# A change to a kernel

A Trainium2 kernel in raw Bass. Each change is traced through the code before it is run; then its result is given, and at the end why.

## The inputs

The reference program's inputs, by name, type and shape:

~~~text
x: float32 [8, 64, 256, 256]
L0_conv_mlp1_w: float32 [192, 64]
L0_conv_mlp1_b: float32 [192]
L0_conv_mlp2_w: float32 [64, 64]
L0_conv_mlp2_b: float32 [64]
L0_conv_sa1_w: float32 [64, 64]
L0_conv_sa2_w: float32 [128, 64]
L0_conv_bn_gamma: float32 [64]
L0_conv_bn_beta: float32 [64]
L1_conv_w1_real: float32 [64, 64, 32, 32]
L1_conv_w1_imag: float32 [64, 64, 32, 32]
L1_conv_w2_real: float32 [64, 64, 32, 32]
L1_conv_w2_imag: float32 [64, 64, 32, 32]
~~~

## The kernel

This version passes the check below. Parts that the changes do not touch are left out, as marked.

~~~python
from contextlib import ExitStack
import concourse.bass as bass
from concourse import mybir
import numpy as np
F32 = mybir.dt.float32
ACT = mybir.ActivationFunctionType
ALU = mybir.AluOpType
AX_X = mybir.AxisListType.X
P = 128
B, C, H, W = 8, 64, 256, 256
M1, M2 = 32, 32
NPIX = H * W
EPS = 1e-5
HALF = H // 2
NS = 4
DIRS = ((0, 1, 2, 3), (2, 3, 0, 1))
TR = 16
NT = H // TR
NQ = B // 2
SP_ = 8
SC = SP_ * W
LAYOUT = ((0, 0, 2), (1, 0, 1), (0, 1, 0), (1, 1, 3))
# ... lines 23 to 28 stand in the diff
OFF = {}
def constants():
    parts = []
    def put(name, a):
        a = np.asarray(a, np.float64)
        full = np.zeros((P, a.shape[1]))
        full[: a.shape[0]] = a
        OFF[name] = (sum(q.shape[1] for q in parts), a.shape[1])
# ... lines 37 to 47 left out
            dmask[branch * C + q * 16: branch * C + (q + 1) * 16, DIRS[branch][q]] = 1
    put("dmask", dmask)
    spread = np.stack([1.0 * (p[:, None] == d * C + c[None, :]) for d in range(2)], 1)
    put("spread", spread.reshape(P, -1))
    both = np.stack([0.5 * ((p[:, None] // C == d) & (c[:, None] // 2 == c[None, :] // 2)) for d in range(2)], 1)
    put("both", both.reshape(P, -1))
    put("sign", np.stack([np.where(p < C, 1.0, -1.0)] * 2, 1))
# ... lines 55 to 66 stand in the diff
    cc, ss = np.cos(a), np.sin(a)
    fc = np.concatenate([cc, -ss, cc, -ss], 1)
    fs = np.concatenate([-ss, -cc, ss, cc], 1)
    fcol = np.stack([fc, fs], 1).reshape(2, P, 2, 4 * M2).transpose(1, 0, 2, 3)
    put("fcol", fcol.reshape(P, -1))
    kx = np.concatenate([np.arange(M1), np.arange(-M1, 0)])
    ar = th * np.outer(kx, row)
# ... lines 74 to 80 left out
def program(nc, x, w1m, b1m, w2m, b2m, sa1, sa2, gamma, beta, wr1, wi1, wr2, wi2, const, out):
    top = ExitStack()
    with top:
        def sem(name):
            return top.enter_context(nc.semaphore(name))
        x1 = nc.dram_tensor("x1_scratch", (NQ, H, 2, C, W), F32, kind="Internal").ap()
        xd = nc.dram_tensor("modes_in", (P, B, 2, KX, M2), F32, kind="Internal").ap()
        yd = nc.dram_tensor("modes_out", (2 * B, KX, M2, C), F32, kind="Internal").ap()
        xd_part = xd.rearrange("(c a) b r k m -> a c b r k m", a=2)
        x_bc = x.rearrange("b c h w -> (b c) (h w)")
        x_rows = x.rearrange("b c h w -> (b c) h w")
        x1_rows = x1.rearrange("q h e c w -> h q e (c w)")
        out_rows = out.rearrange("b c h w -> h (b c) w")
        psum = top.enter_context(nc.psum_tensor("psum", [P, 4096], F32))
        def bank(n, cols=512, parts=P, first=0):
            return psum[first:first + parts, n * 512:n * 512 + cols]
        def sb(ctx, name, shape):
            return ctx.enter_context(nc.sbuf_tensor(name, shape, F32))
        def table(ctx, names):
            t = sb(ctx, "tab_" + "_".join(names), [P, sum(OFF[n][1] for n in names)])
            at, got = 0, {}
            for n in names:
                o, k = OFF[n]
                got[n] = (t[:, at:at + k], const[:, o:o + k])
                at += k
            return got
# ... lines 107 to 114 stand in the diff
            NX = 4
            XT = [sb(ph, f"stat_x{i}", [P, TR * W]) for i in range(NX)]
            stats = sb(ph, "stats", [P, NQ * NT * 8 * 6])
            raw = sb(ph, "raw", [P, NQ, 6])
            st = sb(ph, "st", [P, 6, B])
            ecol = sb(ph, "ecol", [P, NQ * NT * 2])
            erow = sb(ph, "erow", [P, NQ * 2])
            junk = sb(ph, "junk", [P, W])
            names = ["ident", "group", "chan", "halfones", "ones", "dmask", "spread", "npix"]
            T = table(ph, names)
            ident, group, chan, halfones, ones, dmask, spread, npix = (T[n][0] for n in names)
# ... lines 126 to 140 left out
            at = sb(ph, "at", [C, B])
# ... lines 142 to 154 left out
                def _(sp):
                    with sp.Fori(0, NQ) as q:
                        for t in range(NT):
                            sp.wait_ge(stat_dve, q * NT + t + 1)
                            sp.wait_ge(stat_act, q * NT + t + 1)
                            sp.dma_start(XT[t % NX][:, :],
                                         x_bc[bass.ds(q * P, P), t * TR * W:(t + 1) * TR * W]
                                         ).then_inc(s_x[t % NX], 16)
                @block.gpsimd
                def _(pool):
                    for n in names:
                        pool.dma_start(T[n][0], T[n][1]).then_inc(weights, 16)
                    for j in range(2):
                        pool.dma_start(w1d[:, j, :], w1m[0:P, :]).then_inc(weights, 16)
                        pool.dma_start(w2d[:, j, :], w2m).then_inc(weights, 16)
                        for n, v in enumerate((b2m, gamma, beta)):
                            pool.dma_start(vec[j * C:(j + 1) * C, n:n + 1],
                                           v.rearrange("(p a) -> p a", a=1)).then_inc(weights, 16)
                    pool.dma_start(sa1s[:, :], sa1).then_inc(weights, 16)
                    pool.dma_start(sa2s[:, :], sa2).then_inc(weights, 16)
                    pool.dma_start(b1c[:, :], b1m[0:P].rearrange("(p a) -> p a", a=1)).then_inc(weights, 16)
                    pool.dma_start(b1r[:, :], b1m[0:P].rearrange("(a p) -> a p", a=1)).then_inc(weights, 16)
                    pool.wait_ge(weights, 16 * (len(names) + 14))
# ... lines 178 to 200 left out
                def _(dve):
                    dve.sem_inc(stat_dve, NX)
                    for b in range(NQ):
                        for t in range(NT):
                            dve.wait_ge(s_x[t % NX], b * (NT // NX * 16) + (t // NX + 1) * 16)
                            for q in range(8):
                                at = (b * NT + t) * 48 + q * 6
                                last = nc.vector.bn_stats(stats[:, at:at + 6], XT[t % NX][:, q * 512:(q + 1) * 512])
                            last.then_inc(stat_dve, 1)
                        dve.wait_ge(stat_dve, NX + (b + 1) * NT)
                        nc.vector.bn_aggr(raw[:, b, 0:2], stats[:, b * NT * 48:(b + 1) * NT * 48])
                    dve.wait_ge(edge_order, NQ * (NT * 2 + 2) + 1)
                    nc.vector.reduce_sum(raw[:, :, 2:4],
                                         ecol[:, :].rearrange("p (b t e) -> p b e t", t=NT, e=2), axis=AX_X)
                    nc.vector.tensor_copy(raw[:, :, 4:6], erow[:, :].rearrange("p (b e) -> p b e", e=2))
# ... lines 216 to 229 left out
            with nc.Block() as block:
# ... lines 231 to 286 left out
                def _(act):
                    act.wait_ge(prep, at_("std"))
                    act.activation(sm[:, 5, :], sm[:, 4, :], ACT.Sqrt).then_inc(prep, 1)
                    act.wait_ge(prep, at_("bstd"))
                    act.activation(col[:, 3:4], col[:, 2:3], ACT.Sqrt).then_inc(prep, 1)
                    act.wait_ge(prep, at_("gelu"))
                    act.activation(gt[:, :], bank(2, B, C), ACT.Gelu).then_inc(prep, 1)
                    act.wait_ge(prep, at_("exps"))
                    act.activation(soft[:, 3:5, :], soft[:, 1:3, :], ACT.Exp).then_inc(prep, 1)
                @block.vector
                def _(dve):
# ... lines 298 to 409 left out
                    v.tensor_tensor(mb[:, :, :], bart[:, :].unsqueeze(2).to_broadcast([P, B, NS]),
                                    dmask.unsqueeze(1).to_broadcast([P, B, NS]), ALU.mult).then_inc(prep, 1)
                    dve.wait_ge(prep, at_("w2s"))
                    v.tensor_tensor(w2s[:, :, :], bank(2).rearrange('p (b c) -> p b c', b=B),
                                    w2t[:, 0, :].unsqueeze(1).to_broadcast([P, B, C]), ALU.mult).then_inc(prep, 1)
                    dve.wait_ge(prep, at_("cb"))
                    v.tensor_scalar(sm[:, 15, :], bank(3, B), vec[:, 0:1], None, ALU.add).then_inc(prep, 1)
                    dve.wait_ge(prep, at_("cbr"))
                    v.tensor_tensor(params[:, 0:B, 3], sm[:, 15, :], r, ALU.mult).then_inc(prep, 1)
                    dve.wait_ge(prep, at_("rhs"))
                    for b in range(B):
                        last = v.tensor_tensor(rhs[:, b, :, :], w2s[:, b, :].unsqueeze(1).to_broadcast([P, NS, C]),
                                               mb[:, b, :].unsqueeze(2).to_broadcast([P, NS, C]), ALU.mult)
                    last.then_inc(prep, 1)
# ... lines 424 to 430 left out
        ph = ExitStack()
        with ph:
            NU, NV = 6, 4
            OWN = SP_ + 2
            TAPS = SP_ + 1
            U = [sb(ph, f"mix_u{i}", [P, OWN * PITCH]) for i in range(NU)]
            V = [sb(ph, f"mix_v{i}", [P, TAPS * PITCH]) for i in range(NV)]
            XC = [sb(ph, f"centred{i}", [P, SC]) for i in range(4)]
            G = [sb(ph, f"gated{i}", [P, SC]) for i in range(4)]
            one = sb(ph, "one", [P, OWN, 2])
            wcur = [sb(ph, f"wcur{i}", [P, 2, P]) for i in range(2)]
            pcur = [sb(ph, f"pcur{i}", [P, 6]) for i in range(2)]
            loaded = [sem(f"mix_loaded{i}") for i in range(NU)]
# ... lines 444 to 450 stand in the diff
            SHIFT = PITCH + 1
            x1_out = x1.rearrange("q h e c w -> q (e c) h w")
            def rows_of(t):
                return t[:, :].rearrange("p (r w) -> p r w", w=PITCH)
            def loads_of(n):
                return 2 if n % NB in (0, NB - 1) else 1
            def loaded_by(n):
                return 16 * sum(loads_of(m) for m in range(n % NU, n + 1, NU))
            with nc.Block() as block:
                @block.sync
                def _(sp):
                    for n in range(NI):
                        q, t = n // NB, n % NB
                        pair, u = slice(q * P, (q + 1) * P), rows_of(U[n % NU])
                        if n >= NU:
                            sp.wait_ge(conv_done, n - NU + 1)
                        r0 = t * SP_ - 1
                        lo, hi = max(r0, 0), min(r0 + OWN, H)
                        sp.dma_start(u[:, lo - r0:hi - r0, 1:W + 1],
                                     x_rows[pair, lo:hi, :]).then_inc(loaded[n % NU], 16)
                        if t == 0:
                            sp.dma_start(u[:, 0:1, 1:W + 1], x_rows[pair, 0:1, :]).then_inc(loaded[n % NU], 16)
                        if t == NB - 1:
                            sp.dma_start(u[:, OWN - 1:OWN, 1:W + 1], x_rows[pair, H - 1:H, :]
                                         ).then_inc(loaded[n % NU], 16)
                    for k in range(4):
                        sp.wait_ge(stored[k], NI // 4 * 16)
                @block.gpsimd
                def _(pool):
                    nc.gpsimd.memset(one[:, :, :], 1.0).then_inc(one_set, 1)
                    pool.wait_ge(one_set, 1)
                    def pad(n):
                        pool.wait_ge(loaded[n % NU], loaded_by(n))
# ... lines 484 to 488 left out
                    def up(n):
                        pool.wait_ge(padded, min(n + 2, NI))
                        if n >= NV:
                            pool.wait_ge(conv_done, n - NV + 1)
                        k = TAPS * PITCH - 1
                        nc.gpsimd.tensor_copy(V[n % NV][C:P, 0:k], U[n % NU][C:P, SHIFT:SHIFT + k]).then_inc(up_done, 1)
# ... lines 495 to 500 left out
                def _(pe):
                    for n in range(NI):
                        j, k = n // NB % 2, n % 2
                        if n % NB == 0:
                            pe.wait_ge(batch_ready, n // NB + 1)
# ... lines 506 to 509 left out
                        for m in range(2):
                            for q in range(4):
                                for e in range(2):
                                    r0 = 1 - m + q * 2
                                    last = nc.tensor.matmul(bank(k * 4 + q, 512, C, e * C),
# ... lines 515 to 517 left out
                        last.then_inc(conv_done, 1)
                @block.scalar
                def _(act):
                    def low(n):
                        act.wait_ge(padded, n + 1)
                        if n >= NV:
# ... lines 524 to 529 stand in the diff
                            act.wait_ge(batch_ready, n // NB + 1)
                        act.wait_ge(xc_done, n + 1)
                        if n >= 4:
                            act.wait_ge(stored[n % 4], n // 4 * 16)
                        nc.scalar.activation(G[n % 4][:, :], XC[n % 4][:, :], ACT.Sigmoid,
                                             bias=pcur[j][:, 1:2], scale=pcur[j][:, 0:1]).then_inc(sig_done, 1)
                    def store(n):
                        q, y0 = n // NB, n % NB * SP_
# ... lines 538 to 547 stand in the diff
                        if n >= 1:
# ... lines 549 to 560 stand in the diff
                        for e in range(2):
                            h = slice(e * C, (e + 1) * C)
                            b = q * 2 + e
                            nc.vector.tensor_copy(wcur[j][:, e, :], wall[:, b, :])
# ... lines 565 to 578 stand in the diff
                        dve.wait_ge(up_done, n + 1)
                        k = TAPS * PITCH - 1
                        nc.vector.tensor_copy(U[n % NU][C:P, 0:k], U[n % NU][0:C, SHIFT:SHIFT + k]).then_inc(doubled, 1)
# ... lines 582 to 588 stand in the diff
                        dve.wait_ge(conv_done, n + 1)
                        dve.wait_ge(sig_done, n + 1)
                        nc.vector.scalar_tensor_tensor(out=G[n % 4][:, :], in0=psum[:, k * SC:(k + 1) * SC],
# ... lines 592 to 598 stand in the diff
                                                       scalar=1.0, in1=XC[n % 4][:, :],
                                                       op0=ALU.add, op1=ALU.mult,
                                                       accum_out=sums[:, n:n + 1]).then_inc(o_done, 1)
# ... lines 602 to 764 stand in the diff
                    got = []
                    for par in range(2):
                        k = 8 * m + par
                        got.append((par, 0, 4, 0, k))
                        if k == 0:
                            got.append((par, 1, 3, 1, 31 + 2))
                        else:
                            got.append((par, 0, 4, 1, 31 + k))
                    return got
                def col_views(m, par, first, count, sign, pos):
                    src = psum[par * C:(par + 1) * C, (4 + m % 4) * 512:(5 + m % 4) * 512] \
                        .rearrange("p (s g r k) -> p s g r k", s=4, g=2, r=2)[:, first:first + count, sign, :, :]
                    dst = XB[:, 0:2, pos:pos + 2 * count - 1:2, :].rearrange("p r s k -> p s r k")
# ... lines 778 to 832 stand in the diff
                            dst, src = col_views(m, par, slot, count, sign, pos)
                            last = nc.vector.tensor_scalar(dst, src, ncur[par * C:(par + 1) * C, 0:1], None, ALU.mult)
                        last.then_inc(col_dve, 1)
                    def finish(c):
                        dve.wait_ge(col_act, (c + 1) * len(ON_ACT))
                        dve.wait_ge(col_dve, (c + 1) * len(ON_DVE))
# ... lines 839 to 884 stand in the diff
            XF = 2 * CG * W
            wide = sb(ph, "weights_or_rows", [P, 2 * C * MC])
            mid = sb(ph, "modes_or_terms", [P, 2 * 2 * B * MC])
            low = sb(ph, "mixed_or_halves", [P, 2 * M2 * C])
            WT = [wide[:, i * C * MC:(i + 1) * C * MC].rearrange("p (o m) -> p o m", o=C) for i in range(2)]
            XM = [mid[:, i * 2 * B * MC:(i + 1) * 2 * B * MC].rearrange("p (b m) -> p b m", m=MC) for i in range(2)]
            YS = [low[:, i * M2 * C:(i + 1) * M2 * C] for i in range(2)]
            w_loaded = [sem(f"mode_loaded{i}") for i in range(2)]
            y_stored = [sem(f"mode_stored{i}") for i in range(2)]
            mixed, out_act, out_dve, zero = sem("mode_mixed"), sem("mode_out_act"), sem("mode_out_dve"), sem("mode_zero")
# ... lines 895 to 897 left out
            T = table(ph, ["irow", "icol", "sign"])
            irow, icol, sign = (T[n][0] for n in ("irow", "icol", "sign"))
            NX = NG
            XW = x1_kept + [wide[:, i * XF:(i + 1) * XF].rearrange("p (a c w) -> p a c w", a=2, c=CG)
# ... lines 902 to 906 left out
            TS = [sb(ph, f"inv_t{i}", [P, W]) for i in range(2)]
            tab, y_loaded = sem("inv_tables"), sem("inv_y_loaded")
            loaded = [sem(f"inv_loaded{i}") for i in range(NX)]
            stored = [sem(f"inv_stored{i}") for i in range(NX)]
            x_free = sem("inv_x_free")
            y_mean, y_ready, row_done, row_out, col_done, added = (
                sem("inv_" + n) for n in ("y_mean", "y", "row", "row_out", "col", "added"))
# ... lines 914 to 989 left out
                        def rows(n):
                            j, o = n // NR, group_at(n % NR // 4) + n % 4 * 2
                            if n % NR == 0:
                                pe.wait_ge(y_ready, i * 2 + j + 2)
                            pe.wait_ge(row_out, i * (2 * NR) + n + 1)
                            nc.tensor.matmul(bank(6 + n % 2, W),
                                             YY[j][:, o:o + 2, :, :].rearrange("p o r k -> p (o r k)"),
                                             irow, start=True, stop=True).then_inc(row_done, 1)
# ... lines 998 to 1119 left out
~~~

## The check

Each version is built for the chip and then run in the instruction-level simulator with its race detector on. The run must end, and the outputs must be finite and agree with the reference within bounds. A version can fail by a data race, a semaphore race, a deadlock, NaN or inf, wrong values, a read of memory that it has not written, or a refusal by the build. The simulator fills memory that was never written with NaN and refuses most reads of bytes that still belong to an earlier tile. The race detector takes semaphore waits and drains, with what follows from them, as order. Queue order serves between TensorE's matmuls and transposes, except in the row-tile case below; on another engine it does not order a compute instruction's write after an earlier compute instruction's read, whatever the distance. It also counts as data races, when nothing orders them, two engines on one PSUM bank and 32-partition quadrant, reads included; two matmuls from different row tiles of one tiling mode into one bank and quadrant; and two Pool instructions in which different Q7 cores both read or both write the same 16 partitions, the cores being counted from each operand's start partition. A wait on an engine's compute instruction covers its earlier compute instructions. Most reads of SBUF or PSUM bytes last written under another tensor's name are refused, padding included.

## Change 1, to the kernel above

~~~diff
--- before.py
+++ after.py
@@ -23,6 +23,7 @@
 PITCH = W + 2
 NM = M1 + 1
 NP = (NM + 1) // 2
+NM2 = 2 * NP
 KX = 2 * M1
 CG = 8
 NG = C // CG
@@ -55,12 +56,11 @@
     put("npix", np.full((1, B), float(NPIX)))
     th = 2 * np.pi / H
     row = np.arange(H)
-    frow = np.zeros((P, 2, C))
-    for par in range(2):
-        k = np.arange(par, NM, 2)
-        a = th * np.outer(np.arange(P), k)
-        frow[:, par, :len(k)] = np.cos(a)
-        frow[:, par, NP:NP + len(k)] = np.sin(a)
+    frow = np.zeros((P, 2, P))
+    for half in range(2):
+        a = th * np.outer(np.arange(P) + half * P, np.arange(NM))
+        frow[:, half, :NM] = np.cos(a)
+        frow[:, half, NM2:NM2 + NM] = np.sin(a)
     put("frow", frow.reshape(P, -1))
     col = np.arange(W)
     a = 2 * np.pi / W * np.outer(col, np.arange(M2))
@@ -107,8 +107,6 @@
         params = sb(top, "params", [P, B, 4])
         wall = sb(top, "wall", [P, B, P])
         sums = sb(top, "sums", [P, B * NT])
-        sqs = sb(top, "sqs", [P, B * NT])
-        norm2 = sb(top, "norm2", [P, 2, B])
         mrow = sb(top, "mrow", [1, B * C])
         ph = ExitStack()
         with ph:
@@ -444,7 +442,7 @@
             stored = [sem(f"mix_stored{i}") for i in range(4)]
             one_set, batch_ready = sem("mix_one_set"), sem("mix_batch_ready")
             padded, low_done, up_done, doubled = (sem("mix_" + n) for n in ("padded", "v_low", "v_up", "doubled"))
-            xc_done, sig_done, conv_done, sq_done = (sem("mix_" + n) for n in ("xc", "sig", "conv", "sq"))
+            xc_done, sig_done, conv_done = (sem("mix_" + n) for n in ("xc", "sig", "conv"))
             h_done, o_done = sem("mix_h"), sem("mix_o")
             NB = H // SP_
             NI = NQ * NB
@@ -524,6 +522,16 @@
                             act.wait_ge(conv_done, n - NV + 1)
                         k = TAPS * PITCH
                         nc.scalar.activation(V[n % NV][0:C, 0:k], U[n % NU][C:P, 0:k], ACT.Copy).then_inc(low_done, 1)
+                    def centre(n):
+                        j = n // NB % 2
+                        if n % NB == 0:
+                            act.wait_ge(batch_ready, n // NB + 1)
+                        act.wait_ge(loaded[n % NU], loaded_by(n))
+                        if n >= 4:
+                            act.wait_ge(o_done, n - 3)
+                        nc.scalar.activation(XC[n % 4][:, :].rearrange("p (r w) -> p r w", w=W),
+                                             rows_of(U[n % NU])[:, 1:SP_ + 1, 1:W + 1],
+                                             ACT.Identity, bias=pcur[j][:, 4:5]).then_inc(xc_done, 1)
                     def gate(n):
                         j = n // NB % 2
                         if n % NB == 0:
@@ -538,10 +546,8 @@
                         act.wait_ge(o_done, n + 1)
                         act.dma_start(x1_out[q:q + 1, :, y0:y0 + SP_, :].rearrange("b p r w -> (b p) r w"),
                                       G[n % 4][:, :].rearrange("p (r w) -> p r w", w=W)).then_inc(stored[n % 4], 16)
-                    def square(n):
-                        nc.scalar.activation(XC[n % 4][:, :], G[n % 4][:, :], ACT.Square,
-                                             accum_out=sqs[:, n:n + 1]).then_inc(sq_done, 1)
                     for n in range(3):
+                        centre(n)
                         low(n)
                     gate(0)
                     for n in range(NI):
@@ -549,12 +555,10 @@
                             store(n - 1)
                         if n + 1 < NI:
                             gate(n + 1)
-                        if n >= 1:
-                            square(n - 1)
                         if n + 3 < NI:
+                            centre(n + 3)
                             low(n + 3)
                     store(NI - 1)
-                    square(NI - 1)
                 @block.vector
                 def _(dve):
                     def take(q, j):
@@ -565,14 +569,6 @@
                             nc.vector.tensor_copy(pcur[j][h, 0:4], params[h, b, :])
                             last = nc.vector.tensor_scalar(pcur[j][h, 4:5], params[h, b, 2:3], -1.0, None, ALU.mult)
                         last.then_inc(batch_ready, 1)
-                    def centre(n):
-                        j = n // NB % 2
-                        dve.wait_ge(loaded[n % NU], loaded_by(n))
-                        if n >= 4:
-                            dve.wait_ge(sq_done, n - 3)
-                        nc.vector.tensor_scalar(XC[n % 4][:, :].rearrange("p (r w) -> p r w", w=W),
-                                                rows_of(U[n % NU])[:, 1:SP_ + 1, 1:W + 1],
-                                                pcur[j][:, 4:5], None, ALU.add).then_inc(xc_done, 1)
                     def double(n):
                         dve.wait_ge(xc_done, n + 1)
                         dve.wait_ge(low_done, n + 1)
@@ -582,7 +578,6 @@
                     take(0, 0)
                     dve.wait_ge(batch_ready, 1)
                     for n in range(2):
-                        centre(n)
                         double(n)
                     for n in range(NI):
                         q, j, k = n // NB, n // NB % 2, n % 2
@@ -592,7 +587,6 @@
                                                        scalar=pcur[j][:, 3:4], in1=G[n % 4][:, :],
                                                        op0=ALU.add, op1=ALU.mult).then_inc(h_done, 1)
                         if n + 2 < NI:
-                            centre(n + 2)
                             double(n + 2)
                         dve.wait_ge(h_done, n + 1)
                         nc.vector.scalar_tensor_tensor(out=G[n % 4][:, :], in0=G[n % 4][:, :],
@@ -602,163 +596,118 @@
                         if n % NB == NB // 2 and q + 1 < NQ:
                             take(q + 1, 1 - j)
                             dve.wait_ge(batch_ready, q + 2)
-        ph = ExitStack()
-        with ph:
-            T = table(ph, ["both", "ident"])
-            sv = sb(ph, "norm2_values", [P, 10, B])
-            n2_tab, n2 = sem("norm2_table"), sem("norm2_steps")
-            with nc.Block() as block:
-                @block.sync
-                def _(sp):
-                    for n in ("both", "ident"):
-                        sp.dma_start(*T[n]).then_inc(n2_tab, 16)
-                @block.tensor
-                def _(pe):
-                    pe.wait_ge(n2_tab, 32)
-                    for b in range(B):
-                        nc.tensor.matmul(psum[0:1, 512 + b * C:512 + (b + 1) * C], params[0:C, b, 2:3],
-                                         T["ident"][0][0:C, 0:C], start=True, stop=True)
-                    pe.wait_ge(n2, 2)
-                    for d in range(2):
-                        last = nc.tensor.matmul(psum[:, d * 1024:d * 1024 + 2 * NQ], T["both"][0][:, d * P:(d + 1) * P],
-                                                sv[:, 2, :], start=True, stop=True)
-                    last.then_inc(n2, 1)
-                @block.scalar
-                def _(act):
-                    act.wait_ge(n2, 6)
-                    nc.scalar.activation(sv[:, 7, :], sv[:, 6, :], ACT.Sqrt).then_inc(n2, 1)
-                @block.vector
-                def _(dve):
-                    v = nc.vector
-                    inv = 1.0 / NPIX
-                    v.reduce_sum(sv[:, 0, 0:NQ], sums[:, :].rearrange("p (q n) -> p q n", q=NQ), axis=AX_X)
-                    v.reduce_sum(sv[:, 0, NQ:B], sqs[:, :].rearrange("p (q n) -> p q n", q=NQ), axis=AX_X).then_inc(n2, 1)
-                    dve.wait_ge(n2, 1)
-                    v.tensor_scalar(sv[:, 2, :], sv[:, 0, :], inv, None, ALU.mult).then_inc(n2, 1)
-                    dve.wait_ge(n2, 3)
-                    for d in range(2):
-                        v.tensor_copy(sv[:, 4, d::2], psum[:, d * 1024:d * 1024 + NQ])
-                        v.tensor_copy(sv[:, 8, d::2], psum[:, d * 1024 + NQ:d * 1024 + 2 * NQ])
-                    v.tensor_scalar(mrow[:, :], bank(1, B * C, 1), float(NPIX), None, ALU.mult).then_inc(n2, 1)
-                    dve.wait_ge(n2, 4)
-                    v.tensor_tensor(sv[:, 5, :], sv[:, 4, :], sv[:, 4, :], ALU.mult).then_inc(n2, 1)
-                    dve.wait_ge(n2, 5)
-                    v.scalar_tensor_tensor(out=sv[:, 6, :], in0=sv[:, 8, :], scalar=EPS, in1=sv[:, 5, :],
-                                           op0=ALU.add, op1=ALU.subtract).then_inc(n2, 1)
-                    dve.wait_ge(n2, 7)
-                    v.reciprocal(norm2[:, 0, :], sv[:, 7, :]).then_inc(n2, 1)
-                    dve.wait_ge(n2, 8)
-                    v.scalar_tensor_tensor(out=norm2[:, 1, :], in0=sv[:, 4, :], scalar=-float(NPIX),
-                                           in1=norm2[:, 0, :], op0=ALU.mult, op1=ALU.mult)
         KEPT = 1
         x1_kept = [sb(top, f"x1_tile{i}", [P, 2, CG, W]) for i in range(KEPT)]
         ph = ExitStack()
         with ph:
-            T = table(ph, ["ident", "frow", "fcol"])
-            ident = T["ident"][0]
+            T = table(ph, ["frow", "fcol", "both", "ident"])
             frow = T["frow"][0].rearrange("p (a m) -> p a m", a=2)
             fcol = T["fcol"][0].rearrange("p (a k m) -> p a k m", a=2, k=2)
+            both, ident = T["both"][0], T["ident"][0]
             NX = 4
             XW = [sb(ph, f"fwd_x{i}", [P, 2, CG, W]) for i in range(NX - KEPT)] + x1_kept
-            ED = [[sb(ph, f"fwd_{n}{i}", [P, CG, W]) for n in ("sum", "diff")] for i in range(2)]
-            RS = [sb(ph, f"fwd_rows{i}", [P, 512]) for i in range(2)]
             A = [sb(ph, f"fwd_cols{i}", [P, 2, 4 * NP, C]) for i in range(2)]
             XB = sb(ph, "fwd_modes", [C, 3, KX, M2])
+            junk = [sb(ph, f"fwd_junk{i}", [P, 2, 2 * W]) for i in range(2)]
+            part = [sb(ph, f"fwd_part{i}", [P, C // 2]) for i in range(2)]
+            wide = sb(ph, "fwd_wide", [P, 2, C // 2, 2])
+            onecol = sb(ph, "fwd_ones", [P, 1])
+            sv = sb(ph, "norm2_values", [P, 6, B])
+            vcur = sb(ph, "norm2_now", [P, 2])
             ncur = sb(ph, "ncur", [P, 2])
             tab, loaded = sem("fwd_tables"), [sem(f"fwd_loaded{i}") for i in range(NX)]
-            sum_done, diff_done = sem("fwd_sum"), sem("fwd_diff")
-            row_done, row_out, tr_done, tr_out = (sem("fwd_" + n) for n in ("row", "row_out", "tr", "tr_out"))
+            row_done, row_out, sq_done = sem("fwd_row"), sem("fwd_row_out"), sem("fwd_squares")
             col_done, col_act, col_dve = (sem("fwd_" + n) for n in ("col", "col_act", "col_dve"))
-            cur, neg_done, modes_stored = (sem("fwd_" + n) for n in ("cur", "neg", "stored"))
-            NR = C // 2
+            neg_done, modes_stored = sem("fwd_neg"), sem("fwd_stored")
+            n2, spread_done, sum_done, var_done, std_done, cur = (
+                sem("norm2_" + n) for n in ("means", "spread", "sum", "var", "std", "cur"))
+            recip_done = sem("norm2_recip")
+            RC = 4
+            NR = C // RC
+            GP = C // 2
             PARTS = 5
             ON_ACT, ON_DVE = (0, 2), (1, 3, 4)
-            def part_after(n):
-                g = n % NR
-                return g // 4 + 1 if g % 4 == 3 and g // 4 + 1 < PARTS else None
-            def copy_after(n):
-                g = n % NR
-                return g // 4 if g % 4 == 2 and g // 4 < PARTS else None
+            def loaded_by(t):
+                return (t // NX + 1) * 32
             with nc.Block() as block:
                 @block.sync
                 def _(sp):
-                    for n in ("ident", "frow", "fcol"):
+                    for n in ("frow", "fcol", "both", "ident"):
                         sp.dma_start(*T[n]).then_inc(tab, 16)
-                    with sp.Fori(0, B // 2) as i:
-                        for G0 in range(2 * NG):
-                            sp.wait_ge(sum_done, i * (2 * NG) + G0 + 1)
-                            sp.wait_ge(diff_done, i * (2 * NG) + G0 + 1)
-                            for a in range(2):
-                                g = G0 % NG * CG
-                                sp.dma_start(XW[G0 % NX][:, a, :, :].rearrange("p c w -> p (c w)"),
-                                             x1_rows[a * P:(a + 1) * P, bass.ds(i, 1), G0 // NG, g * W:(g + CG) * W]
-                                             .rearrange("p b k -> p (b k)")).then_inc(loaded[G0 % NX], 16)
-                def loaded_by(i, G0):
-                    return i * (2 * NG // NX * 32) + (G0 // NX + 1) * 32
+                    for t in range(B * NG):
+                        c, g = t // NG, t % NG * CG
+                        if t >= NX:
+                            sp.wait_ge(row_done, 2 * (t - NX + 1))
+                            sp.wait_ge(sq_done, 4 * (t - NX + 1))
+                        for a in (1, 0):
+                            sp.dma_start(XW[t % NX][:, a, :, :].rearrange("p c w -> p (c w)"),
+                                         x1_rows[a * P:(a + 1) * P, c // 2, c % 2, g * W:(g + CG) * W]
+                                         ).then_inc(loaded[t % NX], 16)
                 @block.tensor
                 def _(pe):
-                    pe.sem_inc(row_done, 8)
-                    pe.sem_inc(tr_done, 2)
-                    pe.wait_ge(tab, 48)
-                    def rows(i, n):
-                        G0, cp = n // 4, n % 4
-                        if cp == 0:
-                            pe.wait_ge(sum_done, i * (2 * NG) + G0 + NX + 1)
-                            pe.wait_ge(diff_done, i * (2 * NG) + G0 + NX + 1)
-                        pe.wait_ge(row_out, i * (2 * NR) + n + 1)
-                        for par in range(2):
-                            last = nc.tensor.matmul(bank(n % 2, 512, C, par * C), frow[:, par, :],
-                                                    ED[G0 % 2][par][:, 2 * cp:2 * cp + 2, :],
-                                                    start=True, stop=True)
+                    pe.wait_ge(tab, 64)
+                    for b in range(B):
+                        nc.tensor.matmul(psum[0:1, 2048 + b * C:2048 + (b + 1) * C], params[0:C, b, 2:3],
+                                         ident[0:C, 0:C], start=True, stop=True)
+                    pe.wait_ge(n2, 1)
+                    for d in range(2):
+                        last = nc.tensor.matmul(bank(5 + d, NQ), both[:, d * P:(d + 1) * P], sv[:, 1, 0:NQ],
+                                                start=True, stop=True)
+                    last.then_inc(n2, 1)
+                    def rows(c, n):
+                        t, c0 = c * NG + n // 2, n % 2 * RC
+                        if c0 == 0:
+                            pe.wait_ge(loaded[t % NX], loaded_by(t))
+                        if c * NR + n >= 2:
+                            pe.wait_ge(row_out, c * NR + n - 1)
+                        for k in range(RC):
+                            for s in range(2):
+                                at = n % 2 * 1024 + k * 256 + s * P
+                                for a in range(2):
+                                    last = nc.tensor.matmul(psum[:, at:at + P],
+                                                            XW[t % NX][:, a, c0 + k, s * P:(s + 1) * P],
+                                                            frow[:, a, :], start=(a == 0), stop=(a == 1))
                         last.then_inc(row_done, 1)
-                    def transposes(i, n):
-                        pe.wait_ge(row_out, i * (2 * NR) + 2 + n + 1)
-                        pe.wait_ge(tr_out, i * (2 * NR) + n + 1)
-                        for q in range(4):
-                            at = (2 + n % 2) * 512 + q * P
-                            last = nc.tensor.transpose(psum[:, at:at + P], RS[n % 2][:, q * P:(q + 1) * P], ident)
-                        last.then_inc(tr_done, 1)
-                    def columns(c, buf, m, first=False):
+                    def norm(c):
+                        if c >= 1:
+                            pe.wait_ge(col_act, c * len(ON_ACT))
+                            pe.wait_ge(col_dve, c * len(ON_DVE))
+                        pe.wait_ge(spread_done, c + 1)
+                        nc.tensor.matmul(psum[:, 4095:4096], wide[:, :, :, :].rearrange("p a g c -> p (a g c)"),
+                                         onecol[:, :], start=True, stop=True).then_inc(sum_done, 1)
+                    def columns(c, m):
                         if m == 0:
-                            pe.wait_ge(tr_out, c * NR + NR + 2)
-                            if not first:
-                                pe.wait_ge(col_act, c * len(ON_ACT))
-                                pe.wait_ge(col_dve, c * len(ON_DVE))
+                            pe.wait_ge(row_out, c * NR + NR)
+                            if c == 0:
+                                pe.wait_ge(n2, 3)
+                        if m == 3:
+                            pe.wait_ge(var_done, c + 1)
                         if m == 4:
                             pe.wait_ge(col_act, c * len(ON_ACT) + 1)
                         for p in range(4 * m, min(4 * m + 4, 17)):
-                            wide = 2 if p < 16 else 1
+                            pair = 2 if p < 16 else 1
                             at = (4 + m % 4) * 512 + p % 4 * P
                             for q in range(4):
                                 a, k = q // 2, q % 2
                                 mode = k * 2 * NP + 2 * p
                                 last = nc.tensor.matmul(
-                                    psum[0:wide * C, at:at + P],
-                                    A[buf][:, a, mode:mode + wide, :].rearrange("p m c -> p (m c)"),
+                                    psum[0:pair * C, at:at + P],
+                                    A[c % 2][:, a, mode:mode + pair, :].rearrange("p m c -> p (m c)"),
                                     fcol[:, a, k, :], start=(q == 0), stop=(q == 3))
                         last.then_inc(col_done, 1)
-                    def body(i, first):
-                        for j in range(2):
-                            c, skip = i * 2 + j - 1, first and j == 0
-                            one = first and j == 1
-                            if j == 1:
-                                rows(i, NR)
-                            if not skip:
-                                columns(c, 1 - j, 0, one)
-                            if j == 0:
-                                rows(i, 0)
-                            for n in range(j * NR, (j + 1) * NR):
-                                m = None if skip else part_after(n)
-                                if n + 1 < (j + 1) * NR:
-                                    rows(i, n + 1)
-                                transposes(i, n)
-                                if m is not None:
-                                    columns(c, 1 - j, m, one)
-                    body(0, True)
-                    with pe.Fori(1, B // 2) as i:
-                        body(i, False)
+                    for c in range(B):
+                        for n in range(NR):
+                            rows(c, n)
+                            if c == 0:
+                                continue
+                            if n == 0:
+                                norm(c - 1)
+                                columns(c - 1, 0)
+                            if n % 2 == 1 and n // 2 + 1 < PARTS:
+                                columns(c - 1, n // 2 + 1)
+                    norm(B - 1)
                     for m in range(PARTS):
-                        columns(B - 1, 1, m)
+                        columns(B - 1, m)
                 def col_copies(m):
                     if m == 4:
                         return [(0, 0, 1, 1, 63)]
@@ -778,55 +727,91 @@
                     return dst, src
                 @block.scalar
                 def _(act):
-                    act.sem_inc(row_out, 2)
-                    def copies(c, m, first=False):
+                    def squares(t):
+                        c = t // NG
+                        act.wait_ge(loaded[t % NX], loaded_by(t))
+                        if t % NG == 0 and c >= 2:
+                            act.wait_ge(spread_done, c - 1)
+                        for g in range(4):
+                            k = 4 * t + g
+                            if k >= 2:
+                                act.wait_ge(sq_done, k - 1)
+                            nc.scalar.activation(junk[g % 2][:, :, :],
+                                                 XW[t % NX][:, :, 2 * g:2 * g + 2, :].rearrange("p a c w -> p a (c w)"),
+                                                 ACT.Square,
+                                                 accum_out=part[c % 2][:, k % GP:k % GP + 1]).then_inc(sq_done, 1)
+                    def root(c):
+                        act.wait_ge(var_done, c + 1)
+                        nc.scalar.activation(vcur[:, 1:2], vcur[:, 0:1], ACT.Sqrt).then_inc(std_done, 1)
+                    def copies(c, m):
                         if m == ON_ACT[0]:
                             act.wait_ge(cur, c + 1)
-                            if not first:
+                            if c >= 1:
                                 act.wait_ge(modes_stored, c * 48)
                         act.wait_ge(col_done, c * PARTS + m + 1)
                         for par, slot, count, sign, pos in col_copies(m):
                             dst, src = col_views(m, par, slot, count, sign, pos)
                             last = nc.scalar.activation(dst, src, ACT.Copy, scale=ncur[par * C:(par + 1) * C, 0:1])
                         last.then_inc(col_act, 1)
-                    def store(c, cs):
+                    def store(c):
                         act.wait_ge(neg_done, c + 1)
-                        for part, r, q, w in ((0, 0, 0, 2), (1, 0, 2, 1), (1, 1, 0, 1)):
-                            act.dma_start(xd_part[part, :, cs, r:r + w, :, :].rearrange("p b r k m -> p (b r k m)"),
+                        for half, r, q, w in ((0, 0, 0, 2), (1, 0, 2, 1), (1, 1, 0, 1)):
+                            act.dma_start(xd_part[half, :, c, r:r + w, :, :].rearrange("p r k m -> p (r k m)"),
                                           XB[:, q:q + w, :, :].rearrange("p r k m -> p (r k m)")).then_inc(modes_stored, 16)
-                    def body(i, first):
-                        for j in range(2):
-                            c, skip = i * 2 + j - 1, first and j == 0
-                            for n in range(j * NR, (j + 1) * NR):
-                                act.wait_ge(row_done, i * (2 * NR) + 8 + n + 1)
-                                act.wait_ge(tr_done, i * (2 * NR) + n + 1)
-                                nc.scalar.activation(RS[n % 2][:, :], bank(n % 2), ACT.Copy).then_inc(row_out, 1)
-                                if not skip:
-                                    if copy_after(n) in ON_ACT:
-                                        copies(c, copy_after(n), first)
-                                    if n % NR == 4 * PARTS + 2:
-                                        store(c, bass.ds(c, 1))
-                    body(0, True)
-                    with act.Fori(1, B // 2) as i:
-                        body(i, False)
+                    for t in range(B * NG):
+                        c, g = t // NG - 1, t % NG
+                        squares(t)
+                        if c < 0:
+                            continue
+                        if g == 0:
+                            root(c)
+                        if g == 1:
+                            copies(c, 0)
+                        if g == 2:
+                            copies(c, 2)
+                        if g == 6:
+                            store(c)
+                    root(B - 1)
                     for m in ON_ACT:
                         copies(B - 1, m)
-                    store(B - 1, slice(B - 1, B))
+                    store(B - 1)
                     act.wait_ge(modes_stored, B * 48)
                 @block.vector
                 def _(dve):
-                    dve.sem_inc(tr_out, 2)
-                    dve.sem_inc(sum_done, NX)
-                    def sums_of(i, G0):
-                        dve.wait_ge(loaded[G0 % NX], loaded_by(i, G0))
-                        dve.wait_ge(row_done, i * (2 * NR) + 4 * G0 + 4)
-                        nc.vector.tensor_tensor(ED[G0 % 2][0][:, :, :], XW[G0 % NX][:, 0, :, :],
-                                                XW[G0 % NX][:, 1, :, :], ALU.add).then_inc(sum_done, 1)
-                    def take(c, cs):
-                        nc.vector.tensor_copy(ncur[:, :], norm2[:, :, cs].rearrange("p a b -> p (a b)")).then_inc(cur, 1)
+                    v = nc.vector
+                    v.memset(onecol[:, :], 1.0)
+                    v.reduce_sum(sv[:, 0, 0:NQ], sums[:, :].rearrange("p (q n) -> p q n", q=NQ), axis=AX_X)
+                    v.tensor_scalar(sv[:, 1, 0:NQ], sv[:, 0, 0:NQ], 1.0 / NPIX, None, ALU.mult).then_inc(n2, 1)
+                    dve.wait_ge(n2, 2)
+                    for d in range(2):
+                        v.tensor_copy(sv[:, 2, d::2], bank(5 + d, NQ))
+                    v.tensor_scalar(mrow[:, :], psum[0:1, 2048:2048 + B * C], float(NPIX), None, ALU.mult).then_inc(n2, 1)
+                    dve.wait_ge(n2, 3)
+                    v.tensor_tensor(sv[:, 3, :], sv[:, 2, :], sv[:, 2, :], ALU.mult).then_inc(n2, 1)
+                    dve.wait_ge(n2, 4)
+                    v.tensor_scalar(sv[:, 4, :], sv[:, 3, :], EPS, None, ALU.subtract)
+                    v.tensor_scalar(sv[:, 5, :], sv[:, 2, :], -float(NPIX), None, ALU.mult).then_inc(n2, 1)
+                    dve.wait_ge(n2, 5)
+                    def spread(c):
+                        dve.wait_ge(sq_done, GP * (c + 1))
+                        if c >= 1:
+                            dve.wait_ge(sum_done, c)
+                        v.tensor_copy(wide[:, :, :, :], part[c % 2][:, :].unsqueeze(1).unsqueeze(3)
+                                      .to_broadcast([P, 2, GP, 2])).then_inc(spread_done, 1)
+                    def variance(c):
+                        dve.wait_ge(sum_done, c + 1)
+                        v.scalar_tensor_tensor(out=vcur[:, 0:1], in0=psum[:, 4095:4096], scalar=0.5 / NPIX,
+                                               in1=sv[:, 4, c:c + 1], op0=ALU.mult,
+                                               op1=ALU.subtract).then_inc(var_done, 1)
+                    def scales(c):
+                        dve.wait_ge(std_done, c + 1)
+                        v.reciprocal(ncur[:, 0:1], vcur[:, 1:2])
+                        v.reciprocal(vcur[:, 0:1], vcur[:, 1:2]).then_inc(recip_done, 1)
+                        dve.wait_ge(recip_done, c + 1)
+                        v.tensor_tensor(ncur[:, 1:2], vcur[:, 0:1], sv[:, 5, c:c + 1], ALU.mult).then_inc(cur, 1)
                         dve.wait_ge(cur, c + 1)
-                    def copies(c, m, first=False):
-                        if m == ON_DVE[0] and not first:
+                    def copies(c, m):
+                        if m == ON_DVE[0] and c >= 1:
                             dve.wait_ge(modes_stored, c * 48)
                         dve.wait_ge(col_done, c * PARTS + m + 1)
                         for par, slot, count, sign, pos in col_copies(m):
@@ -839,46 +824,35 @@
                         nc.vector.tensor_tensor(XB[:, 0, 0, 0:1], XB[:, 0, 0, 0:1], ncur[0:C, 1:2], ALU.add)
                         nc.vector.tensor_scalar(XB[:, 2, :, :], XB[:, 1, :, :], -1.0, None,
                                                 ALU.mult).then_inc(neg_done, 1)
-                    def body(i, first):
-                        sums_of(i, 0)
-                        for j in range(2):
-                            c, skip = i * 2 + j - 1, first and j == 0
-                            if not skip:
-                                take(c, bass.ds(c, 1))
-                            if not first:
-                                dve.wait_ge(col_done, c * PARTS)
-                            for n in range(j * NR, (j + 1) * NR):
-                                if n % 4 == 1 and n // 4 + 1 < 2 * NG:
-                                    sums_of(i, n // 4 + 1)
-                                c0 = n % NR * 2
-                                dve.wait_ge(tr_done, i * (2 * NR) + 2 + n + 1)
-                                src = bank(2 + n % 2).rearrange("p (c a m) -> p c a m", c=2, a=2)
-                                dst = A[j][:, :, :, c0:c0 + 2].rearrange("p a m c -> p c a m")
-                                for par in range(2):
-                                    last = nc.vector.tensor_copy(dst[:, :, :, par::2],
-                                                                 src[:, :, :, par * C:par * C + 2 * NP])
-                                last.then_inc(tr_out, 1)
-                                if not skip:
-                                    if copy_after(n) in ON_DVE:
-                                        copies(c, copy_after(n), first)
-                                    if n % NR == 4 * PARTS:
-                                        finish(c)
-                    body(0, True)
-                    with dve.Fori(1, B // 2) as i:
-                        body(i, False)
-                    take(B - 1, slice(B - 1, B))
+                    for c in range(B):
+                        if c >= 1:
+                            spread(c - 1)
+                        if c >= 2:
+                            dve.wait_ge(col_done, (c - 1) * PARTS)
+                        for n in range(NR):
+                            c0, m = n * RC, n // 2
+                            dve.wait_ge(row_done, c * NR + n + 1)
+                            nc.vector.tensor_copy(
+                                A[c % 2][:, :, :, c0:c0 + RC].rearrange("p a m c -> p c a m"),
+                                psum[:, n % 2 * 1024:n % 2 * 1024 + 1024]
+                                .rearrange("p (c a m) -> p c a m", c=RC, a=2)[:, :, :, 0:2 * NM2]).then_inc(row_out, 1)
+                            if c == 0:
+                                continue
+                            if n == 0:
+                                variance(c - 1)
+                            if n == 1:
+                                scales(c - 1)
+                            if n % 2 == 1:
+                                if m in ON_DVE:
+                                    copies(c - 1, m)
+                                if m == PARTS:
+                                    finish(c - 1)
+                    spread(B - 1)
+                    variance(B - 1)
+                    scales(B - 1)
                     for m in ON_DVE:
                         copies(B - 1, m)
                     finish(B - 1)
-                @block.gpsimd
-                def _(pool):
-                    pool.sem_inc(diff_done, NX)
-                    with pool.Fori(0, B // 2) as i:
-                        for G0 in range(2 * NG):
-                            pool.wait_ge(loaded[G0 % NX], loaded_by(i, G0))
-                            pool.wait_ge(row_done, i * (2 * NR) + 4 * G0 + 4)
-                            nc.gpsimd.tensor_tensor(ED[G0 % 2][1][:, :, :], XW[G0 % NX][:, 0, :, :],
-                                                    XW[G0 % NX][:, 1, :, :], ALU.subtract).then_inc(diff_done, 1)
         ph = ExitStack()
         with ph:
             MC = 2 * P
~~~

### Trace

1. Hunks in order.
- Constants: `NM2 = 34`; `frow` becomes [P, 2, 128] over 256 rows.
- Top: `sqs` and `norm2` removed.
- Mix phase: `sq_done` and `square` removed; `centre` moves from DVE to ACT (XC, U, `pcur`, `xc_done`).
- The separate norm2 block is removed.
- Forward phase buffers: ED and RS go; `junk`, `part`, `wide`, `onecol`, `sv`, `vcur` arrive, with semaphores `sq_done`, `n2`, `spread_done`, `sum_done`, `var_done`, `std_done`, `recip_done`, `cur`.
- SP: unrolled loads of 64 tiles. PE: means, direct row transforms into banks 0-3, `norm` at column 4095, columns in banks 4-7. ACT: `squares`, `root`, copies, store. DVE: mean setup, `spread`, `variance`, `scales`, copies. Pool block removed.

2. Row table. NM=33, NP=17, NM2=34. Cosines sit in columns 0..32, sines in 34..66, and 33 and 67 are zero. The row matmul has lhsT `XW[..., s*P:(s+1)*P]` (K = 128 rows, M = 128 columns of the image) and rhs `frow[:, a, :]`, summed over a=0,1. The output has image columns on partitions and modes along the free side. DVE takes `0:2*NM2` = 68 = 4*NP into `A[w, s, mode, c]`. Columns read `mode = k*34 + 2*p`, so k=1 starts at 34, where the sines start. At p=16 mode 32 is used with pair 1. The values agree with the old interleaving.

3. Mix, `centre` on ACT. Is `pcur` ready? For n=0, 32, 64, 96 it waits `batch_ready` n//32+1, and `take(q+1)` runs at DVE n=16 of the batch, long before ACT calls `centre(32)` at n=29. Does XC reuse hold? At n=4 it waits `o_done` 1, the DVE product that read XC[0], itself behind `sig_done` 1. At n=127 it waits 124, which is item 123 in slot 3. `double(n)` waits `xc_done` n+1 before overwriting U, and the U reload waits for the conv behind that. `take` overwrites `pcur[1-j]` after `sig_done` waits that cover the last gate and centre of the older batch.

4. Mix, possible cycle. ACT trip n does `store(n-1)` (o_done n), `gate(n+1)` (xc_done n+2, issued at trip n-2 or in the prologue), then `centre(n+3)` (o_done n, already met) and `low(n+3)` (conv_done n). DVE's `double(n+2)` needs `centre(n+2)` and `low(n+2)`, issued at ACT trip n-1, which needs only o_done n-1. No cycle forms. The dropped `sq_done` wait had its increment dropped too.

5. Operands and space. Identity is a ScalarE function and the bias is [P, 1]. DVE reads two PSUM banks in one copy, and the mix phase already reads four in one operand. Per partition: XW with the kept tile 65536, A 69632, XB 24576, junk 8192, tables 1152*4 = 4608, top about 6.8 KiB, small tiles under 1.5 KiB. That is roughly 180 KB of about 208 KiB, and less than with ED and RS.

6. Loads. Tile t waits `row_done` 2(t-3) and `sq_done` 4(t-3). For t=4 these are 2 and 4, exactly tile 0's two row groups and four squares. For t=63 they are 120 and 240, tile 59. `loaded` gains 32 per tile, and `loaded_by(63)` = 512. Both consumers finish before the same semaphore is raised again. The last tile sits in slot 3, which is the kept tile, as before.

7. Row PSUM. Group G writes banks 0-1 or 2-3 after `row_out` G-1, which means copy G-2 is done. Each pair of a=0,1 matmuls finishes before the next start in that bank, so the cleared bits harm nothing. A[c%2] is rewritten after `col_done` (c-1)*5, all columns of c-2: c=2 waits 5, c=7 waits 30.

8. Banks 4-7. The mrow matmuls fill bank 4, means go to banks 5 and 6; DVE reads them before n2=3, and columns(0,0) waits n2 3. `norm(c)` writes bank 7 after all copies of c-1 (col_act 2c, col_dve 3c). Columns m=3 into bank 7 waits `var_done` c+1. Columns m=4 into bank 4 waits `col_act` 2c+1, ACT's copy of m=0. Does any reader share a bank with the writer? None is found.

9. DVE setup. The lines are:
`v.reduce_sum(sv[:, 0, 0:NQ], sums..., axis=AX_X)`
`v.tensor_scalar(sv[:, 1, 0:NQ], sv[:, 0, 0:NQ], 1.0 / NPIX, None, ALU.mult).then_inc(n2, 1)`
The first writes sv row 0, columns 0..3; the second reads the same 16 bytes per partition. Is there a wait between? The `reduce_sum` has no `then_inc`, n2 is 0, and no `wait_ge` or drain stands between them. The removed block had `dve.wait_ge(n2, 1)` exactly there. Does the engine's own queue suffice? The Trainium skill (VectorE: DVE Perf Modes) says its per-op DRAIN does not make a same-engine read-after-write safe, and that AWS's compiler treats one as needing a semaphore. So the read of sv row 0 is unordered with its write on every schedule.

10. Rest of the setup. `sv[:, 2]` is read after n2 3, whose increment follows the copies. `sv[:, 3]` is read after n2 4, and rows 4 and 5 after n2 5. Row 5 and row 4 do not depend on each other. Only the first pair lacks its wait. The counts run 1 (DVE), 2 (PE), 3, 4, 5 with a single source for each, so no semaphore race.

11. Variance. `part` holds squares of channel pair k%32 over both row halves; `wide` repeats it to M = 2*32*2 = 128; the matmul with ones sums over partitions. Times 0.5/NPIX minus (mean² - EPS) gives variance plus EPS. `onecol` is set by DVE before `spread_done` 1, which PE waits on. `part[c%2]` is rewritten at c>=2 after `spread_done` c-1. `junk` reuse waits `sq_done` k-1.

12. `vcur` and `ncur`. The second reciprocal writes `vcur[:, 0:1]` after `std_done`, which covers ACT's read. The product waits `recip_done`, so this same-engine dependency is guarded, unlike step 9. That wait also covers the earlier read of `ncur[:, 1:2]` in `finish`.

13. Possible deadlock in the forward phase. ACT t=8: `root(0)` needs var_done 1, hence sum_done 1, spread_done 1, sq_done 32 (tiles 0..7, already issued). ACT t=10 needs col_done 3, from PE at n=3 on tile 9, already loadable. PE n=7 needs col_act 1, from t=9. ACT t=14 needs `finish` at n=11 on tile 13, loadable after tile 9's squares. The tail has no later loads. It progresses.

14. Weighing. Arithmetic, banks, loads and progress hold on the printed lines. The unordered write and read of `sv[:, 0, 0:NQ]` on VectorE is certain on every schedule, and it comes at the start of the forward block before any value check. The forecast is a data race reported there.

Verdict before the run: it fails with a data race (chance of passing: 4 in 100).

### Result

The version failed with a data race.

~~~text
RaceCondition: Single-core race (core 0)
READ(norm2_values) without proper synchronization with prior op WRITE(norm2_values) which is DVE instruction #1033, but this READ is only synchronized with DVE instructions through #1031.
Prior Instruction I-11269 : DVE TensorReduce out=[dt.float32@norm2_values_set:[[48, 128], [1, 4]]] in=[dt.float32@sums_set:[[128, 128], [32, 4], [1, 32]]] op=AluOpType.add axis=AxisListType.X 
Current Instruction I-11270 : DVE TensorScalarPtr out=[dt.float32@norm2_values_set+8:[[48, 128], [1, 4]]] in=[dt.float32@norm2_values_set:[[48, 128], [1, 4]], 0.0000152587890625] op0=AluOpType.mult reverse0=False op1=AluOpType.bypass reverse1=False apply_transpose=False is_tensor_scalar_addr=False is_scalar_tensor_tensor=False is_tensor_tensor_scan=False negate_second_output=False  update:S[norm2_means]++1
~~~

## Trying a fix

Step 9 found it: DVE #1033, the `reduce_sum` into `norm2_values` row 0, is unordered with the following `tensor_scalar` read, which is synchronized only through #1031. A counted wait between them is missing. A separate semaphore supplies it and leaves the `n2` counts 1 to 5 unchanged.

~~~diff
--- before.py
+++ after.py
@@ -622,5 +622,5 @@
             n2, spread_done, sum_done, var_done, std_done, cur = (
                 sem("norm2_" + n) for n in ("means", "spread", "sum", "var", "std", "cur"))
-            recip_done = sem("norm2_recip")
+            recip_done, total_done = sem("norm2_recip"), sem("norm2_total")
             RC = 4
             NR = C // RC
@@ -781,5 +781,7 @@
                     v = nc.vector
                     v.memset(onecol[:, :], 1.0)
-                    v.reduce_sum(sv[:, 0, 0:NQ], sums[:, :].rearrange("p (q n) -> p q n", q=NQ), axis=AX_X)
+                    v.reduce_sum(sv[:, 0, 0:NQ], sums[:, :].rearrange("p (q n) -> p q n", q=NQ),
+                                 axis=AX_X).then_inc(total_done, 1)
+                    dve.wait_ge(total_done, 1)
                     v.tensor_scalar(sv[:, 1, 0:NQ], sv[:, 0, 0:NQ], 1.0 / NPIX, None, ALU.mult).then_inc(n2, 1)
                     dve.wait_ge(n2, 2)
~~~

The wait on `total_done` 1 follows the reduction's completion, so the scaling reads finished sums. The reduction needs nothing from another engine in this block, so no cycle arises, and `n2` still counts 1 to 5. One more semaphore is used. The other printed same-engine chains, `sv` rows 2 to 5, `vcur` and `ncur`, already have waits. The remaining risk is a fault later in the forward phase that the first one hid. Chance of passing: 84 in 100.

The patched version passed the check.

The pass confirms that the wait on `total_done` orders the reduction before its reader and that no second fault was hidden within the check; the patched version was not run on a chip. The patch cures the fault, and the direct row transforms, ScalarE squares and ScalarE centring all stay. It gives up one semaphore and no overlap with another engine, since `sv` row 1 needs the finished sums anyway.

## Why change 1 failed

Under the check, only waits and drains, with what follows from them, order two VectorE instructions. The Trainium skill's page on VectorE gives the reason: the DRAIN between DVE operations does not make a same-engine read-after-write safe. Before the change, the norm2 block protected this dependency with an increment on its second reduction, whose wait also covered the first.

A chip is exposed too. The page reports stale reads on trn2 when a tile's tail is read by the very next DVE operation. This kernel was not run on a chip.

The trace in hindsight. Step 9 decided it, and the message confirms that pair. Recounted and correct are the load waits 120 and 240 for tile 63, `loaded_by(63)` = 512, the `n2` sequence 1 to 5, the `col_done` waits 5 and 30, and the table size 1152*4 = 4608. One figure in step 5 is slightly off: `params`, `wall`, `sums` and `mrow` take 6784 bytes per partition, about 6.6 KiB, not 6.8 KiB; the total of roughly 180 KB still holds. Step 4 also says too much where it has ScalarE trip n-1 need only `o_done` n-1: by its own list for trip n, `low(n+2)` there also waits `conv_done` n-1. That count is met by item n-2, so still no cycle forms. The patched version, which differs from the failing one only in one semaphore with its increment and wait, settles the doubts of steps 2 to 4, 6 to 8 and 10 to 13 within the check; it settles nothing about the chip.

To carry over. When a block of small dependent VectorE steps is rewritten or moved, see that every read of an earlier result stands behind a drain or a wait that covers its producer, same-engine neighbours included. The increment may sit on a later compute instruction of the producer's engine, as it did in the removed block. When an increment is added back on a shared semaphore, recount every later wait on it on all engines; a separate semaphore leaves those counts alone.
